# A change to a kernel

A Trainium2 kernel in raw Bass. Each change is traced through the code before it is run; then its result is given, and at the end why.

## The inputs

From the reference program:

~~~python
kernel_name = 'mk_cond_seq_d1_seqx_r2_9217c8'
~~~

The reference program's inputs, by name, type and shape:

~~~text
x: float32 [2, 2048, 576]
cond_1152: float32 [2, 576]
L0_cond_g1: float32 [1]
L0_cond_g2: float32 [1]
L0_cond_qkv_w: float32 [1728, 576]
L0_cond_qkv_b: float32 [1728]
L0_cond_qg: float32 [1]
L0_cond_kg: float32 [1]
L0_cond_proj_w: float32 [576, 576]
L0_cond_proj_b: float32 [576]
L0_cond_fc1_w: float32 [2304, 576]
L0_cond_fc1_b: float32 [2304]
L0_cond_fc2_w: float32 [576, 2304]
L0_cond_fc2_b: float32 [576]
L0_cond_ada_w: float32 [3456, 576]
L0_cond_ada_b: float32 [3456]
~~~

## The kernel

This version passes the check below. Parts that the changes do not touch are left out, as marked.

~~~python
from contextlib import ExitStack
import concourse.bass as bass
import numpy as np
from concourse import mybir
F32 = mybir.dt.float32
F32R = mybir.dt.float32r
ACT = mybir.ActivationFunctionType
ALU = mybir.AluOpType
AX = mybir.AxisListType
P = 128
B, N, D = 2, 2048, 576
H, HD = 16, 36
# ... lines 13 to 16 left out
BLK = 512
NIT = N // BLK
TPB = BLK // P
NT = N // P
FC = F // P
PAIRS = H // 2
# ... lines 23 to 25 left out
PKS = 112
VW = 64 + HD + 1
# ... lines 28 to 40 left out
def build(nc, xT, cT, ada, adab, wqkv, qkvb, wp, pb, w1, f1b, w2, f2b, gains, outT):
    qkv_s = nc.dram_tensor("qkv_scratch", (B * NT, P, PAIRS * PW), F32, kind="Internal").ap()
    o_s = nc.dram_tensor("o_scratch", (B * NT, P, D), F32, kind="Internal").ap()
    x1_s = nc.dram_tensor("x1_scratch", (KR, KC, B * N), F32, kind="Internal").ap()
    with ExitStack() as ctx:
# ... lines 46 to 59 left out
        qkv_phase(nc, ctx, sb, ps, xT, cT, ada, adab, wqkv, qkvb, pb, f1b, f2b, gains, qkv_s,
# ... lines 61 to 64 left out
        proj_phase(nc, ctx, sb, ps, o_s, xT, wp, x1_s, ident, mod, gate_b)
        mlp_phase(nc, ctx, sb, ps, x1_s, w1, outT, ones, mod, gate_b, gain, f1b_t, w2_hi, w2_lo)
def qkv_phase(nc, ctx, sb, ps, xT, cT, ada, adab, wqkv, qkvb, pb, f1b, f2b, gains, qkv_s,
# ... lines 68 to 70 left out
    with ExitStack() as st:
# ... lines 72 to 83 left out
        xb = sb(st, "xb", [KR, 2, KC, BLK])
        tmp = sb(st, "tmp", [KR, KC, BLK])
        rb = sb(st, "rb", [P, BLK])
        h_hi = sb(st, "h_hi", [KR, 2, KC, BLK], F32R)
        h_lo = sb(st, "h_lo", [KR, 2, KC, BLK], F32R)
# ... lines 89 to 95 left out
        x_ld = [sem(f"x_ld{j}") for j in range(2)]
        setup, ident_done, ones_done = sem("setup"), sem("ident_done"), sem("ones_done")
        c_exp, c_one, c_rec, c_silu = sem("c_exp"), sem("c_one"), sem("c_rec"), sem("c_silu")
        mod_mm, mod_add, mod_one, mod_done = sem("mod_mm"), sem("mod_add"), sem("mod_one"), sem("mod_done")
        gain_a, gain_c, gain_d = sem("gain_a"), sem("gain_c"), sem("gain_d")
        tanh_done = sem("tanh_done")
        whi_done, wlo_done = sem("whi_done"), sem("wlo_done")
        sq_done, sqlo_done, ss_done, nrm_done = sem("sq_done"), sem("sqlo_done"), sem("ss_done"), sem("nrm_done")
        r_max, r_rec, r_done, xr_done = sem("r_max"), sem("r_rec"), sem("r_done"), sem("xr_done")
        aff_done, hhi_done, hlo_done = sem("aff_done"), sem("hhi_done"), sem("hlo_done")
        qkv_mm, evac_done, sqt_done, red_done = sem("qkv_mm"), sem("evac_done"), sem("sqt_done"), sem("red_done")
        rt_done, t_max, t_rec, t_scl, scale_done = sem("rt_done"), sem("t_max"), sem("t_rec"), sem("t_scl"), sem("scale_done")
        st_dma = [sem(f"st_dma{j}") for j in range(2)]
        MODB, RB = ps[0:KR, 5, :], ps[0:KR, 4, :]
        with nc.Block() as block:
            @block.sync
            def _(sp):
                sp.dma_start(c_t[:], cT).then_inc(c_ld, 16)
                sp.dma_start(adab_t[:], adab).then_inc(small_ld, 16)
                for s in range(2):
                    sp.dma_start(aw[:, s], ada[:, s]).then_inc(aw_ld[s], 16)
                    sp.dma_start(xb[:, s], xT[:, :, s * N:s * N + BLK]).then_inc(x_ld[s], 16)
                for j in range(4):
                    sp.dma_start(gain[:, j:j + 1], gains[j].partition_broadcast(P)).then_inc(gain_ld, 16)
                for q in range(NP):
                    if q >= 1:
                        sp.wait_ge(whi_done, q)
                        sp.wait_ge(wlo_done, q)
                    sp.dma_start(w_raw[:], wqkv[:, :, q * PIECE:(q + 1) * PIECE]).then_inc(w_ld, 16)
                sp.dma_start(bias[:], qkvb.partition_broadcast(P)).then_inc(bias_ld, 16)
                sp.dma_start(pb_t[:], pb).then_inc(late_ld, 16)
                sp.dma_start(f2b_t[:], f2b).then_inc(late_ld, 16)
                sp.dma_start(f1b_t[:], f1b).then_inc(late_ld, 16)
                for s in range(2, 4):
                    sp.wait_ge(mod_mm, s - 1)
                    sp.dma_start(aw[:, s % 2], ada[:, s]).then_inc(aw_ld[s % 2], 16)
                def body(it, first, last):
                    for r in range(B):
                        for t in range(TPB):
                            tt = TPB * (B * it + r) + t
                            sp.wait_ge(scale_done, tt + 1)
                            sp.dma_start(qkv_s[bass.ds(r * NT + TPB * it + t, 1)].rearrange("a p c -> (a p) c"),
                                         stage[:, t % 2].rearrange("p a c -> p (a c)")).then_inc(st_dma[t % 2], 16)
                        if not last:
                            sp.wait_ge(xr_done, B * it + r + 1)
                            sp.dma_start(xb[:, r], xT[:, :, bass.ds(r * N + BLK * it + BLK, BLK)]).then_inc(x_ld[r], 16)
                iterate(sp, NIT, body)
                for s in range(4, 6):
                    sp.wait_ge(mod_mm, s - 1)
                    sp.dma_start(aw[:, s % 2], ada[:, s]).then_inc(aw_ld[s % 2], 16)
                for j in range(2):
                    sp.wait_ge(st_dma[j], 16 * B * N // P // 2)
            @block.gpsimd
            def _(pool):
                pool.memset(ident[:], 0.0).then_inc(setup, 1)
                pool.wait_ge(setup, 1)
                pool.affine_select(out=ident[:], in_=ident[:], compare_op=ALU.not_equal, fill=1.0, base=0,
                                   pattern=[[-1, P]], channel_multiplier=1).then_inc(ident_done, 1)
            def prep_act(act, i, r, part):
                if part == 0:
                    act.wait_ge(x_ld[r], 16 * (i // B + 1) if isinstance(i, int) else 8 * (i - r) + 16)
                    wait(act, hlo_done, i)
                    act.activation(tmp[:], xb[:, r], ACT.Square).then_inc(sq_done, 1)
                    wait(act, qkv_mm, 2 * TPB * (i - 1))
                    act.activation(h_hi[:, r], xb[:, r], ACT.Square).then_inc(sq_done, 1)
                elif part == 1:
                    act.wait_ge(ss_done, i + 1)
                    wait(act, xr_done, i)
                    act.activation(rb[0:KR, :], RB, ACT.Sqrt).then_inc(nrm_done, 1)
                else:
                    act.wait_ge(xr_done, i + 1)
                    if part == 3:
                        act.wait_ge(mod_one, 1)
                    for m in range(KC):
                        act.activation(tmp[:, m], tmp[:, m], ACT.Identity, bias=mod[:, SHIFT_MSA, m, r:r + 1],
                                       scale=mod[:, SCALE_MSA, m, r:r + 1]).then_inc(aff_done, 1)
                    act.wait_ge(aff_done, KC * (i + 1))
                    act.activation(h_hi[:, r], tmp[:], ACT.Copy).then_inc(hhi_done, 1)
            def prep_dve(dve, i, r, part):
                if part == 0:
                    dve.wait_ge(sq_done, 2 * (i + 1))
                    dve.tensor_tensor(h_lo[:, r], tmp[:], f32(h_hi[:, r]), ALU.subtract).then_inc(sqlo_done, 1)
                elif part == 1:
                    dve.wait_ge(nrm_done, i + 1)
                    dve.tensor_scalar(rb[0:KR], rb[0:KR], EPS, None, ALU.max).then_inc(r_max, 1)
                    dve.wait_ge(r_max, i + 1)
                    dve.reciprocal(rb[0:KR], rb[0:KR]).then_inc(r_rec, 1)
                    dve.wait_ge(r_rec, i + 1)
                    dve.tensor_scalar(rb[0:KR], rb[0:KR], float(D) ** 0.5, gain[0:KR, 0:1], ALU.mult,
                                      ALU.mult).then_inc(r_done, 1)
                    dve.wait_ge(r_done, i + 1)
                    dve.tensor_tensor(tmp[:], xb[:, r], rb[0:KR, :].unsqueeze(1).to_broadcast([KR, KC, BLK]),
                                      ALU.mult).then_inc(xr_done, 1)
                else:
                    dve.wait_ge(hhi_done, i + 1)
                    dve.tensor_tensor(h_lo[:, r], tmp[:], f32(h_hi[:, r]), ALU.subtract).then_inc(hlo_done, 1)
            @block.scalar
            def _(act):
                act.wait_ge(c_ld, 16)
                act.activation(c_e[:], c_t[:], ACT.Exp, scale=-1.0).then_inc(c_exp, 1)
                prep_act(act, 0, 0, 0)
                for q in range(NP):
                    act.wait_ge(w_ld, 16 * (q + 1))
                    act.activation(w_hi[:, :, q * PIECE:(q + 1) * PIECE], w_raw[:], ACT.Copy).then_inc(whi_done, 1)
                    if q == 0:
                        prep_act(act, 0, 0, 1)
                    if q == 1:
                        prep_act(act, 0, 0, 3)
                def tile(i, t):
                    tt = TPB * i + t
                    act.wait_ge(evac_done, 2 * tt + 2)
                    wait(act, red_done, tt)
                    act.activation(sqb[:], stage[:, t % 2, :, 0:QK], ACT.Square).then_inc(sqt_done, 1)
                    act.wait_ge(red_done, tt + 1)
                    act.activation(rt[:], ssb[:], ACT.Sqrt).then_inc(rt_done, 1)
                def body(it, first, last):
                    for r in range(B):
                        i = B * it + r
                        more = not (last and r == 1)
# ... lines 215 to 223 stand in the diff
                iterate(act, NIT, body)
                act.wait_ge(mod_add, 2)
                for g in (GATE_MSA, GATE_MLP):
                    act.activation(mod[:, g], mod[:, g], ACT.Tanh).then_inc(tanh_done, 1)
            @block.vector
            def _(dve):
                dve.memset(ones32[:], 1.0).then_inc(ones_done, 1)
                dve.wait_ge(ones_done, 1)
                dve.tensor_copy(ones[:], ones32[:]).then_inc(ones_done, 1)
                dve.wait_ge(c_exp, 1)
                dve.tensor_scalar(c_e[:], c_e[:], 1.0, None, ALU.add).then_inc(c_one, 1)
                dve.wait_ge(c_one, 1)
                dve.reciprocal(c_e[:], c_e[:]).then_inc(c_rec, 1)
                dve.wait_ge(c_rec, 1)
                dve.tensor_tensor(c_s[:], c_t[:], c_e[:], ALU.mult).then_inc(c_silu, 1)
                prep_dve(dve, 0, 0, 0)
                dve.wait_ge(gain_ld, 64)
                dve.tensor_scalar(qscale[:], gain[:, 2:3], gain[:, 3:4], float(HD) ** 0.5, ALU.mult,
                                  ALU.mult).then_inc(gain_a, 1)
                dve.wait_ge(gain_a, 1)
                dve.tensor_scalar(bound[:], qscale[:], -1.0, qscale[:, 0:1], ALU.mult, ALU.min).then_inc(gain_c, 1)
                dve.wait_ge(gain_c, 1)
                dve.tensor_copy(bound_hi[:, 0:1], bound[:]).then_inc(gain_d, 1)
                dve.wait_ge(gain_d, 1)
                dve.tensor_tensor(bound_hi[:, 1:2], bound[:], f32(bound_hi[:, 0:1]), ALU.subtract)
                def modulation(lo, hi, n):
                    dve.wait_ge(small_ld, 16)
                    dve.wait_ge(mod_mm, hi)
                    dve.tensor_tensor(mod[:, lo:hi].rearrange("p s m b -> p (s m) b"),
                                      MODB[:, lo * KC * B:hi * KC * B].rearrange("p (s b) -> p s b", b=B),
                                      adab_t[:, lo * KC:hi * KC].unsqueeze(2).to_broadcast([KR, (hi - lo) * KC, B]),
                                      ALU.add).then_inc(mod_add, 1)
# ... lines 256 to 258 left out
                for q in range(NP):
                    dve.wait_ge(whi_done, q + 1)
                    cols = slice(q * PIECE, (q + 1) * PIECE)
                    dve.tensor_tensor(w_lo[:, :, cols], w_raw[:], f32(w_hi[:, :, cols]), ALU.subtract).then_inc(wlo_done, 1)
                    if q == 0:
                        prep_dve(dve, 0, 0, 1)
                        modulation(0, 2, 1)
                    if q == 1:
                        prep_dve(dve, 0, 0, 2)
                dve.wait_ge(bias_ld, 16)
                def scale(tt, t):
                    dve.wait_ge(rt_done, tt + 1)
                    dve.tensor_scalar(rt[:], rt[:], EPS, None, ALU.max).then_inc(t_max, 1)
                    dve.wait_ge(t_max, tt + 1)
                    dve.reciprocal(rt[:], rt[:]).then_inc(t_rec, 1)
                    dve.wait_ge(t_rec, tt + 1)
                    dve.tensor_scalar(rt[:, :, 0:2], rt[:, :, 0:2], qscale[:, 0:1], None, ALU.mult).then_inc(t_scl, 1)
                    dve.wait_ge(t_scl, tt + 1)
                    qk = stage[:, t % 2, :, 0:QK].rearrange("p a (h d) -> p a h d", d=HD)
                    dve.tensor_tensor(qk, qk, rt[:].unsqueeze(3).to_broadcast([P, PAIRS, 4, HD]),
                                      ALU.mult).then_inc(scale_done, 1)
                def tile(it, i, r, t, first):
                    tt = TPB * i + t
                    for h in range(2):
                        dve.wait_ge(qkv_mm, 2 * tt + h + 1)
                        if not (first and r == 0 and t < 2):
                            dve.wait_ge(st_dma[t % 2], 16 * (2 * i + t // 2))
                        dve.tensor_tensor(stage[:, t % 2, 4 * h:4 * h + 4].rearrange("p (n a) c -> p n (a c)", a=2),
                                          ps[:, 2 * h:2 * h + 2, 0:PIECE],
                                          bias[:, 2 * h * PIECE:(2 * h + 2) * PIECE].rearrange("p (n c) -> p n c", n=2),
                                          ALU.add).then_inc(evac_done, 1)
                    if not (first and r == 0 and t == 0):
                        scale(tt - 1, t + 1)
                    dve.wait_ge(sqt_done, tt + 1)
                    dve.tensor_reduce(ssb[:], sqb[:].rearrange("p a (h d) -> p a h d", d=HD), AX.X, ALU.add).then_inc(red_done, 1)
                def body(it, first, last):
# ... lines 295 to 303 stand in the diff
                modulation(2, 6, 2)
                dve.wait_ge(late_ld, 48)
                dve.wait_ge(tanh_done, 2)
                for j, (g, b_t) in enumerate(((GATE_MSA, pb_t), (GATE_MLP, f2b_t))):
                    dve.tensor_tensor(gate_b[:, j], mod[:, g], b_t[:].unsqueeze(2).to_broadcast([KR, KC, B]),
                                      ALU.mult).then_inc(mod_done, 1)
            @block.tensor
            def _(pe):
                def modulate(s):
                    pe.wait_ge(aw_ld[s % 2], 16 * (s // 2 + 1))
                    for m in range(KC):
                        col = (s * KC + m) * B
                        for k in range(KC):
                            mm = pe.matmul(MODB[:, col:col + B], aw[:, s % 2, k, m * KR:(m + 1) * KR], c_s[:, k],
                                           start=k == 0, stop=k == KC - 1)
                    mm.then_inc(mod_mm, 1)
                def sum_squares(i, r):
                    pe.wait_ge(sqlo_done, i + 1)
                    wait(pe, nrm_done, i)
                    for k in range(KC):
                        for n, part in enumerate((h_hi, h_lo)):
                            mm = pe.matmul(RB, ones[0:KR, 0:KR], part[:, r, k], start=k == 0 and n == 0,
                                           stop=k == KC - 1 and n == 1)
                    mm.then_inc(ss_done, 1)
                pe.wait_ge(c_silu, 1)
                modulate(0)
                pe.wait_ge(ones_done, 2)
                sum_squares(0, 0)
                modulate(1)
                def tile(i, r, t, first):
                    tt = TPB * i + t
                    cols = slice(t * P, (t + 1) * P)
                    for h in range(2):
                        if first and r == 0 and t == 0:
                            pe.wait_ge(wlo_done, 2 * h + 2)
                        if not (first and r == 0 and t == 0):
                            pe.wait_ge(evac_done, 2 * tt + h - 1)
                        for k in range(KC):
                            for n, (a, w) in enumerate(((h_hi, w_hi), (h_hi, w_lo), (h_lo, w_hi))):
                                for q in (2 * h, 2 * h + 1):
                                    mm = pe.matmul(ps[:, q, 0:PIECE], a[:, r, k, cols], w[:, k, q * PIECE:(q + 1) * PIECE],
                                                   start=k == 0 and n == 0, stop=k == KC - 1 and n == 2)
                        mm.then_inc(qkv_mm, 1)
                def body(it, first, last):
                    for r in range(B):
                        i = B * it + r
# ... lines 350 to 356 stand in the diff
                    modulate(s)
def attention_phase(nc, ctx, sb, ps, qkv_s, o_s, w2, ident, bound, bound_hi, w2_hi, w2_lo):
    C = NIT
    with ExitStack() as st:
        def sem(name):
            return ctx.enter_context(nc.semaphore("b_" + name))
        pair = sb(st, "pair", [P, B, NT, PW])
        kT = sb(st, "kT", [PKW, B, 2, N], F32R)
        qT = sb(st, "qT", [PKW, 2, 2, BLK], F32R)
        vp = sb(st, "vp", [P, B, NT, VW])
        prob = sb(st, "prob", [P, 4, 2 * BLK])
        qpack = sb(st, "qpack", [P, TPB, 2, PKS], F32R)
        kpack = sb(st, "kpack", [P, TPB, 2, PKS], F32R)
        osb = sb(st, "osb", [VW, BLK])
        rl = sb(st, "rl", [P, TPB, 2])
        ofin = sb(st, "ofin", [P, 2, TPB, 2, HD])
        w2_raw = sb(st, "w2_raw", [P, 2, DP])
        cst = sb(st, "cst", [P, TPB, 2, 2])
        pair_ld = [sem(f"pair_ld{j}") for j in range(B)]
        w2_ld = [sem(f"w2_ld{j}") for j in range(2)]
        vzero, cst_done, rows_done = sem("vzero"), sem("cst_done"), sem("rows_done")
        q_hi, q_pack, k_hi, k_pack = sem("q_hi"), sem("q_pack"), sem("k_hi"), sem("k_pack")
        tp, qT_done, kT_done, v_done = sem("tp"), sem("qT_done"), sem("kT_done"), sem("v_done")
        s_mm, exp_done, pv_mm = sem("s_mm"), sem("exp_done"), sem("pv_mm")
        o_evac, ot_mm, rl_done, o_fin = sem("o_evac"), sem("ot_mm"), sem("rl_done"), sem("o_fin")
        o_dma = [sem(f"o_dma{j}") for j in range(2)]
        w2hi_done, w2lo_done = sem("w2hi_done"), sem("w2lo_done")
        TP, OT = ps[0:PKW, 6, :], ps[:, 7, :].rearrange("p (t c) -> p t c", t=TPB)
        NU = B * PAIRS * C
        with nc.Block() as block:
            @block.sync
            def _(sp):
                def load(it, r):
                    sp.dma_start(pair[:, r], qkv_s[r * NT:(r + 1) * NT, :, bass.ds(PW * it, PW)]
                                 .rearrange("t p c -> p t c")).then_inc(pair_ld[r], 16)
                def store(it, r, c):
                    u = C * (B * it + r) + c
                    sp.wait_ge(o_fin, u + 1)
                    sp.dma_start(o_s[r * NT + TPB * c:r * NT + TPB * (c + 1), :, bass.ds(2 * HD * it, 2 * HD)]
# ... lines 396 to 399 left out
                def body(it, first, last):
                    for r in range(B):
                        g = B * it + r
                        for c in range(C):
                            if c == 2 and not last:
                                sp.wait_ge(q_pack, 4 * g + 4)
# ... lines 406 to 409 left out
                for j in range(2):
                    sp.wait_ge(o_dma[j], 16 * NU // 2)
            @block.gpsimd
            def _(pool):
                pool.memset(vp[:], 0.0).then_inc(vzero, 1)
                pool.wait_ge(vzero, 1)
                for r in range(B):
                    for h in range(2):
                        pool.memset(vp[:, r, :, 64 * h + HD:64 * h + HD + 1], 1.0).then_inc(vzero, 1)
# ... lines 419 to 421 left out
                def take_v(it, r, first):
                    g = B * it + r
                    pool.wait_ge(pair_ld[r], 16 * (it + 1))
                    if not first:
                        pool.wait_ge(pv_mm, NT * C * (g - 1))
                    for h in range(2):
                        c = QK + h * HD
                        for half in (slice(0, NT // 2), slice(NT // 2, NT)):
                            pool.tensor_scalar(vp[:, r, half, 64 * h:64 * h + HD], pair[:, r, half, c:c + HD], 1.0, None,
# ... lines 431 to 445 left out
            def _(act):
                def body(it, first, last):
                    for r in range(B):
                        for c in range(C):
                            for kt in range(NT):
                                s = NT * (C * (B * it + r) + c) + kt
                                act.wait_ge(s_mm, s + 1)
                                if not (first and r == 0 and c == 0 and kt < 4):
                                    act.wait_ge(pv_mm, s - 3)
                                j = kt % 2
                                act.activation(prob[:, kt % 4], ps[:, 2 * j:2 * j + 2, :].rearrange("p a b -> p (a b)"),
                                               ACT.Exp).then_inc(exp_done, 1)
                iterate(act, PAIRS, body)
            @block.vector
            def _(dve):
                dve.memset(cst[:], 1.0).then_inc(cst_done, 1)
                dve.wait_ge(cst_done, 1)
                dve.tensor_copy(kpack[:, :, :, 3 * HD:PKW], cst[:]).then_inc(rows_done, 1)
                for j in range(2):
                    dve.tensor_scalar(qpack[:, :, :, 3 * HD + j:3 * HD + j + 1], cst[:, :, :, 0:1],
                                      f32(bound_hi[:, j:j + 1]), None, ALU.mult).then_inc(rows_done, 1)
                def pack_q(it, r, c):
                    n = C * (B * it + r) + c
                    dve.wait_ge(pair_ld[r], 16 * (it + 1))
                    src = pair[:, r, TPB * c:TPB * (c + 1), 0:2 * HD].rearrange("p t (h d) -> p t h d", d=HD)
                    dve.tensor_copy(qpack[:, :, :, 0:HD], src).then_inc(q_hi, 1)
                    dve.tensor_copy(qpack[:, :, :, HD:2 * HD], src)
                    dve.wait_ge(q_hi, n + 1)
                    dve.tensor_tensor(qpack[:, :, :, 2 * HD:3 * HD], src, f32(qpack[:, :, :, 0:HD]), ALU.subtract).then_inc(q_pack, 1)
                def pack_k(it, r, c):
                    n = C * (B * it + r) + c
                    dve.wait_ge(pair_ld[r], 16 * (it + 1))
                    src = pair[:, r, TPB * c:TPB * (c + 1), 2 * HD:4 * HD].rearrange("p t (h d) -> p t h d", d=HD)
                    dve.tensor_copy(kpack[:, :, :, 0:HD], src).then_inc(k_hi, 1)
                    dve.tensor_copy(kpack[:, :, :, 2 * HD:3 * HD], src)
                    dve.wait_ge(k_hi, n + 1)
                    dve.tensor_tensor(kpack[:, :, :, HD:2 * HD], src, f32(kpack[:, :, :, 0:HD]), ALU.subtract).then_inc(k_pack, 1)
                def q_out(slot, h, group):
                    dve.wait_ge(tp, group + 1)
                    dve.tensor_copy(qT[:, slot, h], TP).then_inc(qT_done, 1)
                def k_out(r, h, c, group):
                    dve.wait_ge(tp, group + 1)
                    dve.tensor_copy(kT[:, r, h, BLK * c:BLK * (c + 1)], TP).then_inc(kT_done, 1)
                def take_o(u, slot, early):
                    dve.wait_ge(pv_mm, NT * (u + 1))
                    if not early:
                        dve.wait_ge(ot_mm, u)
                    dve.tensor_copy(osb[:], ps[0:VW, 4 + slot, :]).then_inc(o_evac, 1)
                def finish_o(u, slot, early):
# ... lines 495 to 499 left out
                    for h in range(2):
                        mul = dve.tensor_tensor(ofin[:, slot, :, h], OT[:, :, 64 * h:64 * h + HD],
                                                rl[:, :, h:h + 1].to_broadcast([P, TPB, HD]), ALU.mult)
                    mul.then_inc(o_fin, 1)
                for c in range(C):
# ... lines 505 to 510 left out
                for h in range(2):
                    q_out(0, h, 2 * C + h)
                pack_k(0, 1, 0)
                pack_q(0, 0, 1)
                def body(it, first, last):
                    for r in range(B):
                        final = last and r == 1
                        for c in range(C):
                            u = C * (B * it + r) + c
                            group = 2 * C + 2 + 4 * u if not final else 2 * C + 2 + 4 * (NU - C) + 2 * c
# ... lines 521 to 523 left out
                            more_q = not (final and c == C - 1)
                            if more_q:
                                q_out((c + 1) % 2, 0, group)
                            if not start:
                                finish_o(u - 1, (c + 1) % 2, first and r == 0 and c <= 2)
                            if more_q:
                                q_out((c + 1) % 2, 1, group + 1)
                            if not (final and c >= C - 2):
                                if c < C - 2:
                                    pack_q(it, r, c + 2)
                                else:
                                    pack_q(it + r, 1 - r, c + 2 - C)
                            if not final:
                                for h in range(2):
                                    k_out(1 - r, h, c, group + 2 + h)
                                if c < C - 1:
                                    pack_k(it + r, 1 - r, c + 1)
                                elif not (last and r == 0):
                                    pack_k(it + 1, r, 0)
                iterate(dve, PAIRS, body)
                take_o(NU - 1, 1, False)
                finish_o(NU - 1, 1, False)
            @block.tensor
            def _(pe):
                def turn(pack, h, t, mark):
                    mm = pe.transpose(TP[:, t * P:(t + 1) * P], f32(pack[:, t, h, 0:PKW]), ident[:])
                    if mark:
                        mm.then_inc(tp, 1)
                def scores(r, c, kt, u):
                    if kt == 0:
                        pe.wait_ge(qT_done, 2 * (u + 1))
                    if c == 0 and kt % TPB == 0:
                        pe.wait_ge(kT_done, 2 * u + 2 * (kt // TPB + 1))
                    j = kt % 2
                    for h in range(2):
                        mm = pe.matmul(ps[:, 2 * j + h, :], kT[:, r, h, kt * P:(kt + 1) * P], qT[:, c % 2, h],
                                       start=True, stop=True)
                    mm.then_inc(s_mm, 1)
                for c in range(C):
                    pe.wait_ge(k_pack, c + 1)
                    if c == 0:
                        pe.wait_ge(rows_done, 3)
                    for h in range(2):
                        wait(pe, kT_done, 2 * c + h)
                        for t in range(TPB):
                            turn(kpack, h, t, t == TPB - 1)
                pe.wait_ge(q_pack, 1)
                for h in range(2):
                    if h == 0:
                        pe.wait_ge(kT_done, 2 * C)
                    else:
                        pe.wait_ge(qT_done, 1)
                    for t in range(TPB):
                        turn(qpack, h, t, t == TPB - 1)
                for kt in range(2):
                    scores(0, 0, kt, 0)
                def turn_o(u):
                    pe.wait_ge(o_evac, u + 1)
                    if not (isinstance(u, int) and u == 0):
                        pe.wait_ge(o_fin, u)
                    for t in range(TPB):
                        mm = pe.transpose(OT[:, t, 0:VW], osb[:, t * P:(t + 1) * P], ident[0:VW, 0:VW])
                    mm.then_inc(ot_mm, 1)
                def body(it, first, last):
                    for r in range(B):
# ... lines 589 to 632 stand in the diff
    with ExitStack() as st:
        def sem(name):
            return ctx.enter_context(nc.semaphore("c_" + name))
        ob = sb(st, "ob", [P, B, TPB, DP])
        xb = sb(st, "cxb", [KR, B, KC, BLK])
        wp_raw = sb(st, "wp_raw", [KR, KC, DP])
        wp_hi = sb(st, "wp_hi", [KR, KC, DP], F32R)
        wp_lo = sb(st, "wp_lo", [KR, KC, DP], F32R)
        o_hi = sb(st, "o_hi", [KR, B, KC, BLK], F32R)
        o_lo = sb(st, "o_lo", [KR, B, KC, BLK], F32R)
        gated = sb(st, "gated", [KR, 2, BLK])
        wp_ld = sem("wp_ld")
        o_ld = [sem(f"o_ld{j}") for j in range(B)]
        x_ld = [sem(f"x_ld{j}") for j in range(B)]
        pad_done, whi_done, wlo_done = sem("pad_done"), sem("whi_done"), sem("wlo_done")
        tp, hi_done, lo_done = sem("tp"), sem("hi_done"), sem("lo_done")
        proj_mm, gate_done, x1_done = sem("proj_mm"), sem("gate_done"), sem("x1_done")
        x1_dma = [sem(f"x1_dma{j}") for j in range(B)]
        NB = B * NIT
        with nc.Block() as block:
            @block.sync
            def _(sp):
                sp.dma_start(wp_raw[:], wp).then_inc(wp_ld, 16)
                sp.wait_ge(pad_done, 1)
                def load_o(it, r):
                    sp.dma_start(ob[:, r, :, 0:D], o_s[bass.ds(r * NT + TPB * it, TPB)]
                                 .rearrange("t p c -> p t c")).then_inc(o_ld[r], 16)
                def load_x(it, r):
                    sp.dma_start(xb[:, r], xT[:, :, bass.ds(r * N + BLK * it, BLK)]).then_inc(x_ld[r], 16)
                for r in range(B):
                    load_o(0, r)
                    load_x(0, r)
                def body(it, first, last):
                    for r in range(B):
                        i = B * it + r
                        if not last:
# ... lines 669 to 671 left out
                        sp.dma_start(x1_s[:, :, bass.ds(r * N + BLK * it, BLK)], xb[:, r]).then_inc(x1_dma[r], 16)
                        if not last:
# ... lines 674 to 679 left out
            def _(act):
# ... lines 681 to 687 left out
                def body(it, first, last):
                    for r in range(B):
                        i = B * it + r
                        for m in range(KC):
# ... lines 692 to 697 left out
                            if not (last and r == 1):
# ... lines 699 to 701 left out
            def _(dve):
# ... lines 703 to 711 left out
                def body(it, first, last):
                    for r in range(B):
                        i = B * it + r
                        for m in range(KC):
                            j = (KC * r + m) % 2
                            dve.wait_ge(gate_done, KC * i + m + 1)
                            if m == 0:
                                dve.wait_ge(x_ld[r], 16 * (it + 1))
                            dve.tensor_tensor(xb[:, r, m], xb[:, r, m], gated[:, j], ALU.add).then_inc(x1_done, 1)
                            if not (last and r == 1):
# ... lines 722 to 724 left out
            def _(pe):
                def turn(it, i, r, k, early):
                    if k == 0:
                        pe.wait_ge(o_ld[r], 16 * (it + 1))
                    if not (early and k < 2):
                        pe.wait_ge(lo_done, KC * i + k - 1)
                    for t in range(TPB):
                        mm = pe.transpose(ps[0:KR, (r + k) % 2, t * P:(t + 1) * P],
                                          ob[:, r, t, k * KR:(k + 1) * KR], ident[:])
                    mm.then_inc(tp, 1)
                for k in range(KC):
                    turn(0, 0, 0, k, True)
                pe.wait_ge(wlo_done, 1)
                def body(it, first, last):
                    for r in range(B):
                        i = B * it + r
                        pe.wait_ge(lo_done, KC * (i + 1))
                        for m in range(KC):
# ... lines 743 to 750 left out
                            if not (last and r == 1):
                                turn(it + r, i + 1, 1 - r, m, False)
                iterate(pe, NIT, body)
def mlp_phase(nc, ctx, sb, ps, x1_s, w1, outT, ones, mod, gate_b, gain, f1b_t, w2_hi, w2_lo):
    K_SQ, K_SS, K_REC, K_H = 3, 8, 9, 12
    with ExitStack() as st:
        def sem(name):
            return ctx.enter_context(nc.semaphore("d_" + name))
        x1 = sb(st, "x1", [KR, B, KC, BLK])
        tmp = sb(st, "dtmp", [KR, KC, BLK])
        rb = sb(st, "drb", [KR, BLK])
        h_hi = sb(st, "dh_hi", [KR, B, KC, BLK], F32R)
        h_lo = sb(st, "dh_lo", [KR, B, KC, BLK], F32R)
# ... lines 764 to 766 left out
        act32 = sb(st, "act32", [P, 2, BLK])
        a_hi = sb(st, "a_hi", [P, 2, BLK], F32R)
        a_lo = sb(st, "a_lo", [P, 2, BLK], F32R)
        gated = sb(st, "dgated", [KR, 2, BLK])
        x_ld = [sem(f"x_ld{j}") for j in range(B)]
# ... lines 772 to 774 left out
        nrm_done, r_max, r_rec, r_done, xr_done = sem("nrm_done"), sem("r_max"), sem("r_rec"), sem("r_done"), sem("xr_done")
# ... lines 776 to 781 left out
        with nc.Block() as block:
            @block.sync
            def _(sp):
# ... lines 785 to 788 left out
                sp.dma_start(x1[:, 0], x1_s[:, :, 0:BLK]).then_inc(x_ld[0], 16)
                load_w1(0, 0, 0)
                load_w1(1, 1, 0)
                sp.dma_start(x1[:, 1], x1_s[:, :, N:N + BLK]).then_inc(x_ld[1], 16)
                def body(it, first, last):
                    for r in range(B):
                        i = B * it + r
                        for k in range(FC):
                            if not (last and r == 1 and k + 2 >= FC):
                                load_w1((k + 2) % FC, k % 2, FC * i + k + 2)
                            if k == 1 and not (first and r == 0) and not (last and r == 1):
                                sp.wait_ge(out_dma[1 - r], 16 * (it + r))
                                sp.dma_start(x1[:, 1 - r], x1_s[:, :, bass.ds((1 - r) * N + BLK * (it + r), BLK)]
                                             ).then_inc(x_ld[1 - r], 16)
# ... lines 803 to 805 left out
            def act_square(act, it, i, r, m):
                if m == 0:
                    act.wait_ge(x_ld[r], 16 * (it + 1))
# ... lines 809 to 812 left out
            def act_norm(act, i):
                act.wait_ge(ss_done, i + 1)
                wait(act, xr_done, KC * i)
                act.activation(rb[:], RB, ACT.Sqrt).then_inc(nrm_done, 1)
            def act_h(act, i, r, m):
                act.wait_ge(xr_done, KC * i + m + 1)
# ... lines 819 to 823 left out
            def _(act):
# ... lines 825 to 853 left out
                def body(it, first, last):
                    for r in range(B):
                        i = B * it + r
                        more = not (last and r == 1)
                        for k in range(FC):
# ... lines 859 to 861 left out
                            if k == 1 and not (first and r == 0):
                                act.wait_ge(out_done, KC * i)
                                act.dma_start(outT[:, :, bass.ds((1 - r) * N + BLK * (it + r - 1), BLK)],
                                              x1[:, 1 - r]).then_inc(out_dma[1 - r], 16)
                            if more or k + 2 < FC:
                                j = FC * i + k + 2
                                split_w1(k % 2, j, it, FC // 2 * i + k // 2 + 2, k)
                            if more:
# ... lines 870 to 878 left out
                act.dma_start(outT[:, :, 2 * N - BLK:2 * N], x1[:, 1]).then_inc(out_dma[1], 16)
            @block.vector
            def _(dve):
# ... lines 882 to 884 left out
                def reciprocal(i, part):
                    half = slice(part * BLK // 2, (part + 1) * BLK // 2)
# ... lines 887 to 894 left out
                def normed(i, r, m):
                    if m == 0:
                        dve.wait_ge(r_done, i + 1)
                    dve.tensor_tensor(tmp[:, m], x1[:, r, m], rb[:], ALU.mult).then_inc(xr_done, 1)
# ... lines 899 to 918 left out
                def body(it, first, last):
                    for r in range(B):
                        i = B * it + r
                        more = not (last and r == 1)
                        for k in range(FC):
# ... lines 924 to 928 left out
                            if more or k + 2 < FC:
                                split_w1(slot, j + 2)
                            if more:
# ... lines 932 to 942 left out
            def _(pe):
# ... lines 944 to 965 left out
                def body(it, first, last):
                    for r in range(B):
                        i = B * it + r
                        more = not (last and r == 1)
                        for k in range(FC):
# ... lines 971 to 973 left out
                            elif more:
                                fc1(i + 1, 1 - r, 0, False)
                            if k == K_SS and more:
# ... lines 977 to 996 left out
def kernel(x, cond_1152, L0_cond_g1, L0_cond_g2, L0_cond_qkv_w, L0_cond_qkv_b, L0_cond_qg, L0_cond_kg, L0_cond_proj_w,
# ... lines 998 to 1002 left out
    arrays = {
        "xT": rows(n(x).reshape(B * N, D).T, B * N),
# ... lines 1005 to 1019 left out
    outT = nc.dram_tensor("outT", (KR, KC, B * N), F32, kind="ExternalOutput").ap()
    build(nc, ap["xT"], ap["cT"], ap["ada"], ap["adab"], ap["wqkv"], ap["qkvb"], ap["wp"], ap["pb"], ap["w1"], ap["f1b"],
          ap["w2"], ap["f2b"], [ap["g1"], ap["g2"], ap["qg"], ap["kg"]], outT)
    out = run_bass_kernel_spmd(nc, [arrays], core_ids=[0]).results[0]["outT"]
    return np.ascontiguousarray(out.transpose(1, 0, 2).reshape(DP, B * N)[:D].T).reshape(B, N, D)
~~~

## The check

Each version is built for the chip and then run in the instruction-level simulator with its race detector on. The run must end, and the outputs must be finite and agree with the reference within bounds. A version can fail by a data race, a semaphore race, a deadlock, NaN or inf, wrong values, a read of memory that it has not written, or a refusal by the build. The simulator fills memory that was never written with NaN and refuses most reads of bytes that still belong to an earlier tile. The race detector takes semaphore waits and drains, with what follows from them, as order. Queue order serves between TensorE's matmuls and transposes, except in the row-tile case below; on another engine it does not order a compute instruction's write after an earlier compute instruction's read, whatever the distance. It also counts as data races, when nothing orders them, two engines on one PSUM bank and 32-partition quadrant, reads included; two matmuls from different row tiles of one tiling mode into one bank and quadrant; and two Pool instructions in which different Q7 cores both read or both write the same 16 partitions, the cores being counted from each operand's start partition. A wait on an engine's compute instruction covers its earlier compute instructions. Most reads of SBUF or PSUM bytes last written under another tensor's name are refused, padding included.

## Change 1, to the kernel above

~~~diff
--- before.py
+++ after.py
@@ -215,9 +215,10 @@
                         if more:
                             prep_act(act, i + 1, 1 - r, 0)
                         tile(i, 0)
+                        if more:
+                            prep_act(act, i + 1, 1 - r, 1)
                         tile(i, 1)
                         if more:
-                            prep_act(act, i + 1, 1 - r, 1)
                             prep_act(act, i + 1, 1 - r, 2)
                         tile(i, 2)
                         tile(i, 3)
@@ -295,9 +296,11 @@
                     for r in range(B):
                         i = B * it + r
                         more = not (last and r == 1)
+                        if more:
+                            prep_dve(dve, i + 1, 1 - r, 0)
                         for t in range(TPB):
                             tile(it, i, r, t, first)
-                            if more and t < 3:
+                            if more and t in (1, 2):
                                 prep_dve(dve, i + 1, 1 - r, t)
                 iterate(dve, NIT, body)
                 scale(B * N // P - 1, 1)
@@ -350,7 +353,7 @@
                         pe.wait_ge(hlo_done, i + 1)
                         for t in range(TPB):
                             tile(i, r, t, first)
-                            if t == 1 and not (last and r == 1):
+                            if t == 0 and not (last and r == 1):
                                 sum_squares(i + 1, 1 - r)
                 iterate(pe, NIT, body)
                 for s in range(2, 6):
@@ -589,44 +592,47 @@
                         final = last and r == 1
                         for c in range(C):
                             u = C * (B * it + r) + c
-                            for kt in range(NT):
-                                s = NT * u + kt
-                                pe.wait_ge(exp_done, s + 1)
-                                if kt + 2 < NT:
-                                    scores(r, c, kt + 2, u)
-                                elif c + 1 < C:
-                                    scores(r, c + 1, kt + 2 - NT, u + 1)
-                                elif not final:
-                                    scores(1 - r, 0, kt + 2 - NT, u + 1)
-                                group, t = divmod(kt, TPB)
-                                if group < 2:
-                                    if not (final and c == C - 1):
+                            for kt0 in range(0, NT, 2):
+                                steps = (kt0, kt0 + 1)
+                                pe.wait_ge(exp_done, NT * u + kt0 + 2)
+                                for kt in steps:
+                                    if kt + 2 < NT:
+                                        scores(r, c, kt + 2, u)
+                                    elif c + 1 < C:
+                                        scores(r, c + 1, kt + 2 - NT, u + 1)
+                                    elif not final:
+                                        scores(1 - r, 0, kt + 2 - NT, u + 1)
+                                for kt in steps:
+                                    group, t = divmod(kt, TPB)
+                                    if group < 2:
+                                        if not (final and c == C - 1):
+                                            if t == 0:
+                                                if group == 0:
+                                                    pe.wait_ge(q_pack, u + 2)
+                                                    pe.wait_ge(kT_done, 2 * C + 2 * u if not final else 2 * C + 2 * (NU - C))
+                                                pe.wait_ge(qT_done, 2 + 2 * u + group)
+                                            turn(qpack, group, t, t == TPB - 1)
+                                    elif not final:
                                         if t == 0:
-                                            if group == 0:
-                                                pe.wait_ge(q_pack, u + 2)
-                                                pe.wait_ge(kT_done, 2 * C + 2 * u if not final else 2 * C + 2 * (NU - C))
-                                            pe.wait_ge(qT_done, 2 + 2 * u + group)
-                                        turn(qpack, group, t, t == TPB - 1)
-                                elif not final:
-                                    if t == 0:
-                                        if group == 2:
-                                            pe.wait_ge(k_pack, u + C + 1)
-                                            pe.wait_ge(qT_done, 4 + 2 * u)
-                                        else:
-                                            pe.wait_ge(kT_done, 2 * C + 2 * u + 1)
-                                    turn(kpack, group - 2, t, t == TPB - 1)
-                                if kt == 3 and not (first and r == 0 and c == 0):
+                                            if group == 2:
+                                                pe.wait_ge(k_pack, u + C + 1)
+                                                pe.wait_ge(qT_done, 4 + 2 * u)
+                                            else:
+                                                pe.wait_ge(kT_done, 2 * C + 2 * u + 1)
+                                        turn(kpack, group - 2, t, t == TPB - 1)
+                                if kt0 == 2 and not (first and r == 0 and c == 0):
                                     turn_o(u - 1)
-                                if kt == 0:
+                                if kt0 == 0:
                                     if c == 0:
                                         pe.wait_ge(v_done, 4 * (B * it + r) + 4)
                                     if not (first and r == 0 and c < 2):
                                         pe.wait_ge(o_evac, u - 1)
                                 O = ps[:, 4 + c % 2, :]
-                                j = kt % 2
-                                pe.matmul(O[0:64], vp[:, r, kt, 0:64], prob[:, kt % 4, 0:BLK], start=kt == 0, stop=kt == NT - 1)
-                                pe.matmul(O[64:VW], vp[:, r, kt, 64:VW], prob[:, kt % 4, BLK:2 * BLK], start=kt == 0,
-                                          stop=kt == NT - 1).then_inc(pv_mm, 1)
+                                for kt in steps:
+                                    j = kt % 4
+                                    pe.matmul(O[0:64], vp[:, r, kt, 0:64], prob[:, j, 0:BLK], start=kt == 0, stop=kt == NT - 1)
+                                    pe.matmul(O[64:VW], vp[:, r, kt, 64:VW], prob[:, j, BLK:2 * BLK], start=kt == 0,
+                                              stop=kt == NT - 1).then_inc(pv_mm, 1)
                 iterate(pe, PAIRS, body)
                 turn_o(NU - 1)
 def proj_phase(nc, ctx, sb, ps, o_s, xT, wp, x1_s, ident, mod, gate_b):
~~~

### Trace

1. Hunks, in order.
 - ACT body of `qkv_phase`: `prep_act(..., 1)` moves from after `tile(i, 1)` to before it. Touches bank 4 (`RB`), `rb`, `ss_done`, `xr_done`, `nrm_done`.
 - DVE body: `prep_dve(..., 0)` moves from after `tile(..., 0)` to ahead of the t loop; parts 1 and 2 stay after t=1 and t=2. Touches `tmp`, `h_hi`, `h_lo`, `sq_done`, `sqlo_done`.
 - PE body: `sum_squares(i + 1, 1 - r)` moves from after t=1 to after t=0. Touches bank 4, `sqlo_done`, `nrm_done`, `ss_done`.
 - PE body of `attention_phase`: key tiles are taken in pairs, with one `exp_done` wait per pair, two scores, two turns, then two value products. Touches banks 0-7, `prob`, `exp_done`, `s_mm`, `pv_mm`, `tp`.

2. ACT hunk. Part 1 for i+1 waits `ss_done` ≥ i+2 and `xr_done` ≥ i+1. The second comes from DVE part 1 of the earlier block, which DVE passes before block i. The first comes from PE after its `tile(i, 0)`. At i=0: PE `tile(0,0)` needs `hlo_done` 1 and the weights, then `sum_squares(1, 1)` needs `sqlo_done` 2 and `nrm_done` 1. Nothing there needs ACT `tile(0,1)`. The rewrite of `rb` is covered by `xr_done`, whose product was the last reader. This move is closed by `wait(act, xr_done, i)`.

3. PE hunk. `sum_squares` rewrites bank 4 after `wait(pe, nrm_done, i)`, so the previous Sqrt has read it. The squares in `h_hi[:, 1-r]` and `h_lo[:, 1-r]` are read after `sqlo_done` i+2, which rests on `sq_done`. PE tiles use banks 0-3, so bank 4 is not shared with them. Order is kept.

4. DVE hunk, memory side. Part 0 for i+1 writes `h_lo[:, 1-r]`, last read by PE tiles of block i-1. It waits `sq_done` ≥ 2(i+2), and ACT's second square follows `wait(act, qkv_mm, 2 * TPB * (i - 1))`, which for i+1 is 8i, meaning all of block i-1. The write of `tmp` follows `hlo_done` i+1. No memory fault here.

5. DVE hunk, progress side, i=0 (it=0, r=0). DVE now waits first for `sq_done` ≥ 4. ACT part 0 for block 1 waits `x_ld[1]` ≥ 16·(1//2+1)=16. The setup load `sp.dma_start(xb[:, s], ...)` with s=1 gives it. It also waits `hlo_done` ≥ 1, given by part 2 of the preamble, and `qkv_mm` ≥ 0 at most. So i=0 advances. DVE then does tiles 0 to 3. Inside them `scale(tt - 1, t + 1)` runs for tt=1,2,3, so `scale_done` reaches 3 when block 0 ends. The scale of tile 3 is deferred to the next block's tile 0.

6. Same side, i=1 (it=0, r=1). `more` is true: NIT = 2048/512 = 4, so the first trip is not the last. DVE begins with `prep_dve(dve, 2, 0, 0)`, whose first line is `dve.wait_ge(sq_done, 2 * (i + 1))`, here ≥ 6. Blocks 0 and 1 have given 2 each, so the count is 4.
 Can ACT give the other two? `prep_act(act, 2, 0, 0)` opens with `act.wait_ge(x_ld[r], ...)`: 16·(2//2+1)=32; the register form 8·(2-0)+16 is also 32. `x_ld[0]` stands at 16 from setup.

7. Who raises `x_ld[0]` to 32? Only SP's `sp.dma_start(xb[:, r], xT[...]).then_inc(x_ld[r], 16)` with it=0, r=0. SP reaches it after the four stores of block 0, each behind `sp.wait_ge(scale_done, tt + 1)`. For t=3, tt=3 and the wait is `scale_done` ≥ 4.
 The fourth increment is `scale(3, ...)`. DVE calls that in `tile(it, 1, 1, 0, first)`, where tt=4: `if not (first and r == 0 and t == 0): scale(tt - 1, t + 1)`. That call now stands behind the `sq_done` ≥ 6 wait on the same engine.

8. Could another path break the loop? The only `scale` outside the tiles is `scale(B * N // P - 1, 1)` after the whole iteration. `sq_done` is raised only by the two squares in part 0, both behind the `x_ld` wait. The load that SP must issue is after the store wait in SP's own stream. The instruction streams wait in order, so SP cannot issue the load early. The cycle is: DVE `sq_done` 6 → ACT `x_ld[0]` 32 → SP `scale_done` 4 → DVE `scale(3)`. The body of `iterate` is left out, but every form must run block 1 after block 0 with these arguments.

9. Was the earlier order free of it? DVE ran `tile(..., 1, 1, 0)` first. Its evacuations need PE's products, and `scale(3)` needs `rt_done` 4 from ACT `tile(0, 3)`, already behind ACT. `scale_done` became 4, SP stored and loaded, and ACT part 0 ran. Only then did DVE need `sqt_done` 5. Thus placing part 0 after tile 0 was what released the load.

10. Attention hunk, banks. At kt0, PE waits for exp of kt0 and kt0+1, then writes scores kt0+2 into banks 0-1 and kt0+3 into banks 2-3. Both pairs of banks have been read. Last pair of a chunk: kt 14, 15 lead to scores 0, 1 of the next chunk, with `qT_done` 2(u+2) waited; that chunk's `q_out` pair belongs to turns at kt 0-7.

11. Attention hunk, progress. ACT exp of s=kt0+3 needs `pv_mm` ≥ s-3 = kt0, met by the previous pair's products, so ACT can go ahead by two while PE does the current ones. `prob` slot kt%4 is rewritten only after that count. At s=4, `pv_mm` ≥ 1 comes from pair 0. The turns keep their order and `turn_o(u-1)` still follows turn kt=3. At kt0=0 both products follow the `v_done` and `o_evac` waits. No new cycle shows in the printed lines; some of DVE's `take_o` placement is left out.

12. Weighing. The attention regrouping, the ACT move and the PE move hold on the lines shown. The DVE move makes a closed four-wait loop in the second block of the first phase, met on every schedule and before attention begins. No data fault was found ahead of it. The forecast is a hang in `qkv_phase`, with DVE at `sq_done` ≥ 6, ACT at `x_ld[0]` ≥ 32 and SP at `scale_done` ≥ 4.

Verdict before the run: it deadlocks (chance of passing: 2 in 100).

### Result

The version deadlocked.

~~~text
DeadlockException: Deadlock detected!
simulate(): machine quiescent with 6 timeline(s) still parked — deadlock:
  Core 0: DVE waits for ACT, ACT waits for SP, SP waits for DVE.
  The program has branches, so an instruction said to be still to come may never run.
  Core 0: DVE is stuck at I-658 (TensorTensor, kernel.py:177): a_sq_done (Sem127) is 4 and must be >= 6. ACT I-302 (Activation, kernel.py:158) would add 1, but comes 1 instruction after I-301, where ACT is stuck; 7 more instructions would add to it.
  Core 0: ACT is stuck at I-301 (EventSemaphore, just before kernel.py:158): a_x_ld0 (Sem108) is 16 and must be >= 32. SP I-89 (DMACopy, kernel.py:141) would add 16, but comes 1 instruction after I-87, where SP is stuck; 1 more instruction would add to it.
  Core 0: SP is stuck at I-87 (DMACopy, kernel.py:137): a_scale_done (Sem146) is 3 and must be >= 4. DVE I-672 (TensorTensor, kernel.py:279) would add 1, but comes 8 instructions after I-658, where DVE is stuck; 20 more instructions would add to it.
  Core 0: PL is stuck at I-2947 (EventSemaphore, just before kernel.py:417): barrier_Pool_Activation_PE_DVE_SP_gather (Sem96) is 0 and must be >= 4. ACT I-2938 (Drain, just before kernel.py:459) would add 1, but comes 135 instructions after I-301, where ACT is stuck; 15 more instructions would add to it.
  Core 0: PE is stuck at I-1537 (EventSemaphore, just before kernel.py:328): a_sqlo_done (Sem128) is 2 and must be >= 3. DVE I-658 (TensorTensor, kernel.py:177) would add 1, but DVE is stuck at it; 3 more instructions would add to it.
~~~

## Trying a fix

Steps 6 to 8 already found this ring. I-658 is part 0 of block 2 (`a_sq_done` 4 of 6), I-301 is ACT's load wait (`a_x_ld0` 16 of 32), and I-87 is SP's store wait (`a_scale_done` 3 of 4). I-672, the deferred scale, comes 8 instructions behind I-658 on DVE.

~~~diff
--- before.py
+++ after.py
@@ -279,5 +279,5 @@
                     dve.tensor_tensor(qk, qk, rt[:].unsqueeze(3).to_broadcast([P, PAIRS, 4, HD]),
                                       ALU.mult).then_inc(scale_done, 1)
-                def tile(it, i, r, t, first):
+                def tile(it, i, r, t, first, more):
                     tt = TPB * i + t
                     for h in range(2):
@@ -291,4 +291,6 @@
                     if not (first and r == 0 and t == 0):
                         scale(tt - 1, t + 1)
+                    if more and t == 0:
+                        prep_dve(dve, i + 1, 1 - r, 0)
                     dve.wait_ge(sqt_done, tt + 1)
                     dve.tensor_reduce(ssb[:], sqb[:].rearrange("p a (h d) -> p a h d", d=HD), AX.X, ALU.add).then_inc(red_done, 1)
@@ -297,8 +299,6 @@
                         i = B * it + r
                         more = not (last and r == 1)
-                        if more:
-                            prep_dve(dve, i + 1, 1 - r, 0)
                         for t in range(TPB):
-                            tile(it, i, r, t, first)
+                            tile(it, i, r, t, first, more)
                             if more and t in (1, 2):
                                 prep_dve(dve, i + 1, 1 - r, t)
~~~

Part 0 now follows the deferred `scale`, so `scale_done` reaches 4, SP stores and loads, and ACT's squares run. It still precedes tile 0's `sqt_done` wait, and ACT issues part 0 before that square. PE's `sum_squares` after tile 0 needs nothing from tile 1. The same producers cover `tmp`, `h_lo`, `rb` and bank 4. The remaining risk is the attention regrouping, which has not yet run; its printed waits close, though some DVE lines are hidden. Chance of passing: 88 in 100.

The patched version passed the check.

The pass confirms that the ring is gone and that the attention regrouping, run with it, raises no second fault; no run tested a hunk alone, and the patched version was not run on a chip. It cures the fault. Part 0 gives up its lead over tile 0's evacuations and deferred scale, but still precedes that tile's `sqt_done` wait. By the printed lines, issuing SP's load, which itself needs only `xr_done`, ahead of that block's stores would also take the store wait out of the ring.

## Why change 1 failed

A wait holds back everything after it in its engine's stream, so a wait must not stand ahead of work that its own fulfilment needs. This rule comes from the code and the message. In the kernel before the change, SP's late load was harmless, because the whole of tile 0, with its deferred scale, ran before part 0.

A chip would hang too (not run): the Trainium skill's page on debugging hangs lists unsatisfiable semaphore waits as a cause.

The trace in hindsight. The forecast was right, by the real cause. Steps 6 and 7 decided it, and step 8 closed the ring.

Step 12 is false in "a closed four-wait loop". The ring has three waits, `sq_done`, `x_ld[0]` and `scale_done`, on three engines; the fourth item in step 8 is the `scale(3)` instruction, not a wait.

Steps 2, 3, 10 and 11 agree with the patched version's pass, which keeps those hunks, though no run tested one alone. Step 8 leaned on the unseen body of `iterate`, and step 11 on partly unseen `take_o` placement. The trace named no second fault, and none showed.

To carry over. When a wait is moved earlier in an engine's stream, follow it through each engine's stream, DMA queue included, and check that no link needs work that now stands behind it, such as a scale deferred from the previous block. Do it with real counts past the first block, since the first can still pass on setup loads.
